# A change to a kernel

A Trainium2 kernel in raw Bass for eight cores. Each change is traced through the code before it is run; then its result is given, and at the end why.

## The inputs

From the reference program:

~~~python
kernel_name = 'mk_sandwich_d2_jaxref_1024_3e81e3'
~~~

The reference program's inputs, by name, type and shape, before any split over the cores:

~~~text
L0_attn_x: float32 [8, 4096, 1024]
L0_attn_gamma: float32 [1024]
L0_attn_w_qkv: float32 [3072, 1024]
L0_attn_w_out: float32 [1024, 1024]
L0_ffn_rhs: float32 [1024, 1024]
L1_attn_gamma: float32 [1024]
L1_attn_w_qkv: float32 [3072, 1024]
L1_attn_w_out: float32 [1024, 1024]
L1_ffn_qweights: int32 [6, 1024, 1024]
L1_ffn_scales: float32 [6, 1024, 64]
L1_ffn_biases: float32 [6, 1024]
L1_ffn_lora_a: float32 [6, 32, 1024]
L1_ffn_lora_b: float32 [6, 1024, 32]
L1_ffn_ln_gamma: float32 [3, 1024]
L1_ffn_ln_beta: float32 [3, 1024]
~~~

## The kernel

This version passes the check below. Parts that the changes do not touch are left out, as marked.

~~~python
import numpy as np
import ml_dtypes
import concourse.bass as bass
import concourse.mybir as mybir
from concourse.bass_utils import run_bass_kernel_spmd
F32 = mybir.dt.float32
BF16 = mybir.dt.bfloat16
I32 = mybir.dt.int32
AF = mybir.ActivationFunctionType
ALU = mybir.AluOpType
AX = mybir.AxisListType
BF = ml_dtypes.bfloat16
SEQ = 4096
D = 1024
NT = SEQ // 128
# ... lines 16 to 25 left out
class Prog:
# ... lines 27 to 56 left out
        self.vc = 0
# ... lines 58 to 64 left out
    def add(self, eng, fn, waits=(), inc=None, dma=False, chain=True):
# ... lines 66 to 73 left out
        for s, _ in ws:
# ... lines 75 to 79 left out
    def barrier(self):
        ws = [(s, self.c(s)) for s in self.counts if self.c(s) > 0]
        for eng in self.ENGINES:
            self.add(eng, _nop, waits=ws)
# ... lines 84 to 88 left out
                    def f(eng):
                        hw = {}
                        own = {}
                        for (e, fn, waits, incs, dma, chain) in steps:
                            if e != name:
                                continue
                            pend = []
                            if name != "tensor" and chain:
                                for (s, v) in own.items():
                                    if v > hw.get(s, 0):
                                        pend.append((s, v))
                                        hw[s] = v
                            for (s, v) in waits:
                                if v > hw.get(s, 0):
                                    pend.append((s, v))
                                    hw[s] = v
                            for (s, v) in pend[:-1]:
                                eng.wait_ge(self.sems[s], v)
                            inst = fn(eng)
                            if pend:
                                s, v = pend[-1]
                                inst._wait_ge(self.sems[s], v)
                            for (s, a) in incs:
                                inst.then_inc(self.sems[s], a)
                                if not dma:
                                    own[s] = own.get(s, 0) + a
# ... lines 115 to 131 left out
        self.epscol = A("epscol", [128, 1], F32)
        assert self.off <= nc.sbuf_top, f"SBUF over budget: {self.off}"
        self.ps2 = [nc.alloc_psum_tensor(f"pp{i}", [128, 1024], F32) for i in range(4)]
        self.pf = [self.ps2[i // 2][:, i % 2 * 512:(i % 2 + 1) * 512] for i in range(6)]
# ... lines 136 to 163 left out
    p.vc = p.c("vc")
def engine_queues(p):
    def PE(fn, *waits, inc=False):
        p.add("tensor", fn, waits=[w for w in waits if w], inc="mm" if inc else None)
        return ("mm", p.c("mm"))
    def DV(fn, *waits):
        return ("ve", p.add("vector", fn, waits=[w for w in waits if w], inc="ve"))
    def AC(fn, *waits):
        return ("ae", p.add("scalar", fn, waits=[w for w in waits if w], inc="ae", chain=False))
    def GP(fn, *waits):
        return ("ge", p.add("gpsimd", fn, waits=[w for w in waits if w], inc="ge"))
    def DMA(out, in_, sem, *waits):
        v = p.add("sync", lambda e: e.dma_start(out=out, in_=in_),
                  waits=[w for w in waits if w], inc=sem, dma=True, chain=False)
        return (sem, v)
    return PE, DV, AC, GP, DMA
def rsqrt_eps(DV, var, y, vh, t, *waits):
    DV(lambda e: e.tensor_scalar(vh, var, 1e-5, -0.5, ALU.add, ALU.mult), *waits)
    DV(lambda e: e.tensor_scalar(y.bitcast(I32), vh.bitcast(I32), -0.5, 519526879.0,
                                 ALU.mult, ALU.add))
    for _ in range(3):
        DV(lambda e: e.scalar_tensor_tensor(t, y, y, vh, ALU.mult, ALU.mult))
        tok = DV(lambda e: e.tensor_scalar(y, t, 1.5, y, ALU.add, ALU.mult))
    return tok
def quantise_rhs(p, M, S, io, free):
    rhsT, rhs, rrow, rq = io["rhsT"], io["rhs"], io["rrow"], io["rq"]
    PE, DV, AC, GP, DMA = engine_queues(p)
    rb_free = None
    for o in range(NF):
        for hf in (0, 1):
# ... lines 194 to 201 left out
    for k, c in ((0, S.rsc), (1, S.rin)):
        st = ("rr", p.add("sync", lambda e, k=k, c=c: e.dma_start(
            out=rrow[k].rearrange("(o p) -> p o", p=128), in_=c[:], allow_slow_non_contiguous=True),
            waits=[d], inc="rr", dma=True, chain=False))
# ... lines 206 to 218 left out
def fold_weights(p, M, S, io):
    qwT, scT, laN, lbT, wfold = (io[k] for k in ("qwT", "scT", "laN", "lbT", "wfold"))
    PE, DV, AC, GP, DMA = engine_queues(p)
# ... lines 222 to 228 left out
    q_free, s_free, o_free = [None] * 2, [None] * 2, [None] * 2
# ... lines 230 to 238 left out
    def dequant(n):
# ... lines 240 to 242 left out
        a = AC(lambda e: e.activation(qf, S.fqi[:, s, :], AF.Identity, bias=S.neg1[:],
                                      scale=1.0 / 7.5), d1, neg1_ok)
        s_free[s] = mul[n] = GP(lambda e: e.tensor_mul(qf, qf, S.fsc[:, s, :]), a, d2)
# ... lines 246 to 256 left out
        for hf in (0, 1):
# ... lines 258 to 273 left out
    for _ in range(4):
# ... lines 275 to 282 left out
def centre_biases(p, M, S, io, free):
    PE, DV, AC, GP, DMA = engine_queues(p)
    rb_free = None
    for i in range(3):
        for hf in (0, 1):
# ... lines 288 to 292 left out
        DV(lambda e: e.tensor_scalar(S.fws[:, 1:2], S.fws[:, 0:1], 1.0 / D, None, ALU.mult))
        DV(lambda e, i=i: e.tensor_scalar(M.bc[:, i, :], M.bcol[:, 2 * i, :], S.fws[:, 1:2], None,
                                          ALU.subtract), ("dc", p.dc))
class AttnMem:
    def __init__(self, nc, base):
# ... lines 298 to 300 left out
        def put(name, shape, dt, at=None):
            nonlocal off
            size = int(np.prod(shape[1:])) * {F32: 4, BF16: 2, I32: 4}[dt]
            o = off if at is None else at
            t = nc.alloc_sbuf_tensor_at("s_" + name, shape, dt, offset=o)
            if at is None:
                off += (size + 31) & ~31
            assert o + size <= self.end, (name, o + size, self.end)
            self.at[name] = o
            return t, o
        self.kT, okT = put("kT", [128, 8, 4096], BF16)
        self.v, ov = put("v", [128, 32, 1024], BF16)
        self.bst, _ = put("bst", [128, 2, 2, 6], F32)
        self.mv, _ = put("mv", [128, 2, 2], F32)
        self.r8, _ = put("r8", [128, 4], F32)
        self.y8, _ = put("y8", [128, 4], F32)
        self.t8, _ = put("t8", [128, 4], F32)
        self.cf, _ = put("cf", [128, 2, 2], F32)
        self.kmax, _ = put("kmax", [128, 8, 8], F32)
        self.qmax, _ = put("qmax", [128, 8, 8], F32)
        self.negM, _ = put("negM", [128, 8, 8], F32)
        self.gq, _ = put("gq", [128, 8], F32)
        self.sel, _ = put("sel", [128, 2, 128], BF16)
        self.rmx, _ = put("rmx", [128, 8], F32)
        self.rsc, _ = put("rsc", [128, 8], F32)
        self.rin, _ = put("rin", [128, 8], F32)
        self.eps, _ = put("eps", [128, 32], F32)
        self.fws, _ = put("fws", [128, 2], F32)
        self.neg1, _ = put("neg1", [128, 1], F32)
# ... lines 330 to 335 left out
        self.prep, opr = put("prep", [128, 2, 1024], BF16)
        self.sq, _ = put("sq", [128, 4, 512], BF16)
# ... lines 338 to 340 left out
        self.fqi, _ = put("fqi", [128, 2, 1024], I32, at=oxn)
        self.fqf, _ = put("fqf", [128, 2, 1024], F32, at=oxn)
        self.fsc, _ = put("fsc", [128, 2, 1024], F32, at=ox)
        self.fla, _ = put("fla", [32, 1024], BF16, at=ox + 8192)
        self.flb, _ = put("flb", [32, 1024], BF16, at=ox + 10240)
        self.fo, _ = put("fo", [128, 2, 1024], BF16, at=opr)
# ... lines 347 to 350 left out
        self.q, _ = put("q", [128, 2, 8, 512], BF16, at=oxn)
        self.feat, _ = put("feat", [128, 2, 8, 512], BF16, at=owk)
        self.probs, _ = put("probs", [128, 4, 1024], BF16, at=oq)
        self.dl, _ = put("dl", [128, 2, 1024], F32, at=oq)
        self.rb, _ = put("rb", [128, 512], F32, at=owv + 8192)
        self.ri, _ = put("ri", [128, 1024], F32, at=owv + 12288)
        self.rq, _ = put("rq", [128, 512], BF16, at=owv + 10240)
        self.y, _ = put("y", [128, 2, 1024], F32, at=opr)
        self.rcp, _ = put("rcp", [128, 2, 512], F32, at=owv)
        self.hi, _ = put("hi", [128, 512], BF16, at=owv + 4096)
        self.lo, _ = put("lo", [128, 512], BF16, at=owv + 5120)
        self.qb, _ = put("qb", [128, 1024], BF16, at=owv + 6144)
        pc = owv + 11264
        self.pst, _ = put("pst", [128, 2, 6], F32, at=pc)
        self.pmv, _ = put("pmv", [128, 2, 2], F32, at=pc + 64)
        self.pc, _ = put("pc", [128, 2, 8], F32, at=pc + 96)
def emit_attn(p, M, S, io, layer, made=None, side=None, side_A=None, q1=None, ahead=None):
    x_src, x_dst = io["x_src"], io["x_dst"]
    wqkvT, woutT, qspill = io["wqkvT"], io["woutT"], io["qspill"]
    gc = M.gcol[:, layer, :]
    PE, DV, AC, GP, DMA = engine_queues(p)
    pf = [t[:] for t in M.pf]
    DV(lambda e: e.memset(S.sel[:, 0, :], 1.0 / 32.0))
    sel_ok = DV(lambda e: e.memset(S.sel[:, 1, :], 1.0 / 128.0))
# ... lines 375 to 390 stand in the diff
            d = DV(lambda e, i=i: e.bn_aggr(S.mv[:, i, :], S.bst[:, i, :, :]))
        r8, y8, cf = S.r8, S.y8, S.cf
        AC(lambda e: e.activation(r8[:, 0:2], S.mv[:, :, 1], AF.Sqrt), d)
        a = AC(lambda e: e.activation(r8[:, 2:4], S.mv[:, :, 1], AF.Sqrt, bias=M.epscol[:]), d,
               ("vc", p.vc))
        DV(lambda e: e.reciprocal(y8[:, 0:2], r8[:, 2:4]), a)
        DV(lambda e: e.tensor_mul(r8[:, 0:2], r8[:, 0:2], y8[:, 0:2]))
        DV(lambda e: e.tensor_scalar(r8[:, 0:2], r8[:, 0:2], 32.0, 1e-12, ALU.mult, ALU.max))
        DV(lambda e: e.reciprocal(r8[:, 0:2], r8[:, 0:2]))
        DV(lambda e: e.scalar_tensor_tensor(cf[:, :, 1], r8[:, 0:2], 32.0, y8[:, 0:2], ALU.mult,
# ... lines 401 to 412 stand in the diff
        C, i, s = t // 4, t % 2, (t // 4) % 2
        for j in range(NF):
            tok = PE(lambda e, j=j, i=i: e.transpose(
                M.pb[i][:, j, :], S.prep[:, i, j * 128:(j + 1) * 128], M.ident_bf[:]),
                *((applied[t], pb_free[i], ("dc", p.dc)) if j == 0 else ()), inc=(j == NF - 1))
        prep_free[i] = tok
# ... lines 419 to 425 left out
    def load_w(m, off, tiles, *waits):
        for fi in tiles:
            w_in[m, fi] = DMA(stage(m, fi)[:], wqkvT[fi * 128:(fi + 1) * 128, off:off + D],
                              f"sw{m}{fi}", *waits)
    def cast_w(m, fi, eng):
        wb, g = ((S.wk, gc), (S.wq, S.gq), (S.wv, gc))[m]
        src = stage(m, fi)
        if eng == "v":
            tok = DV(lambda e: e.tensor_scalar(wb[:, fi, :], src[:], g[:, fi:fi + 1], None, ALU.mult),
                     w_in[m, fi], gq_ok)
        elif eng == "a":
            tok = AC(lambda e: e.activation(wb[:, fi, :], src[:], AF.Copy, scale=g[:, fi:fi + 1]),
                     w_in[m, fi], gq_ok)
        else:
            tok = GP(lambda e: e.tensor_scalar(wb[:, fi, :], src[:], g[:, fi:fi + 1], 0.0, ALU.mult,
                                               ALU.add), w_in[m, fi], gq_ok)
# ... lines 442 to 448 stand in the diff
        transposes(0)
        transposes(1)
        load_w(1, 0, range(8))
        prep_stats(2)
        transposes(2)
        transposes(3)
# ... lines 455 to 469 left out
    def load_q(qt):
        q_in[qt] = DMA(S.q[:, qt % 2, :, :], qspill[qt], f"sq{qt % 2}", q_free[qt % 2], q_store[qt])
    def load_wo(tiles, *waits):
        for fi in tiles:
            wo_in[fi] = DMA(S.wost[fi][:], woutT[fi * 128:(fi + 1) * 128, :], f"sw0{fi}", *waits)
    def centre_wo(fi, wq_free):
        for hf in (0, 1):
            DV(lambda e, hf=hf: e.bn_stats(
                S.bst[:, 0, hf, :], S.wost[fi][:, hf * 512:(hf + 1) * 512]), wo_in[fi])
        DV(lambda e: e.bn_aggr(S.mv[:, 0, :], S.bst[:, 0, :, :]))
        return DV(lambda e: e.tensor_scalar(
            S.wo[:, fi, :], S.wost[fi][:], S.mv[:, 0, 0:1], None, ALU.subtract), wq_free)
    def guards():
        for C in range(1, NQ):
            DV(lambda e, C=C: e.tensor_max(S.kmax[:, :, C], S.kmax[:, :, C], S.kmax[:, :, C - 1]))
        DV(lambda e: e.tensor_scalar(S.negM[:], S.qmax[:], -0.5 * C1, None, ALU.mult))
        return DV(lambda e: e.scalar_tensor_tensor(S.negM[:], S.kmax[:], -0.5 / C1, S.negM[:],
                                                   ALU.mult, ALU.add))
    for C in range(NQ):
# ... lines 489 to 493 left out
        def norm(i):
            nonlocal nn
            b = nn % 2
            mv = PE(lambda e, i=i, b=b: e.matmul(pf[4 + b], M.ones128[:], S.sq[:, i % 4, :],
                                                 start=True, stop=True, skip_group_check=True),
                    sq_tok[i], nrm_free[b], ("vc", p.vc), inc=True)
            sq_free[i % 4] = mv
            dst = S.kmax if i < 8 else S.qmax
            nrm_free[b] = DV(lambda e, i=i, b=b, C=C: e.reduce_max(
                dst[:, i % 8, C:C + 1], pf[4 + b], axis=AX.X), mv)
            nn += 1
        for g in range(24):
# ... lines 506 to 509 left out
            for fi in range(NF):
                if g < 16:
                    fn = lambda e, b=b, fi=fi, o=o, wb=wb, xn=xn: e.matmul(
                        pf[b], wb[:, fi, o * 128:(o + 1) * 128], xn[:, fi, :],
                        start=(fi == 0), stop=(fi == NF - 1))
                else:
                    tt, hf = o // 2, o % 2
                    fn = lambda e, b=b, fi=fi, tt=tt, hf=hf, xn=xn: e.matmul(
                        pf[b], xn[:, fi, tt * 128:(tt + 1) * 128],
# ... lines 519 to 521 left out
            if g < 8:
                ev = AC(lambda e, o=o, b=b, C=C: e.activation(
                    S.kT[:, o, C * 512:(C + 1) * 512], pf[b], AF.Copy), tok, kt_free if C == NQ - 1 else None,
                    *(cast_all if C else ()))
                sq_tok[g] = GP(lambda e, o=o, C=C: e.tensor_mul(
# ... lines 527 to 586 left out
    for _ in extra:
        pass
    if side_A:
        done = [(s, p.c(s)) for s in ("ve", "fo0", "fo1")]
        for eng in ("sync", "vector", "gpsimd"):
            p.add(eng, _nop, waits=done)
# ... lines 593 to 599 left out
    PO = [M.pb32[0][:], M.pb32[1][:]]
    st = {"rs": nrm_free[0], "misc": nrm_free[1], "hl": None}
    s_free = [(grp_free[0], grp_free[1]), (grp_free[2], grp_free[3])]
    po_free = [pb_free[0], pb_free[1]]
# ... lines 604 to 627 left out
        tok = AC(lambda e, b=b, w=w, sl=sl, h=h, qt=qt: e.activation(
            S.probs[:, sl, 0:w], PS[b][:, 0:w], AF.Exp, bias=S.negM[:, h, qt:qt + 1], scale=1.0),
            s_tok[i], negM_ok, probs_free[sl])
        s_free[b] = (tok,)
# ... lines 632 to 637 left out
    def emit_AV(i, ready):
        qt, h, pr = steps[i]
        po, sl = PO[h % 2], i % 4
# ... lines 641 to 688 left out
    xb_in, xb_free = {}, [wo_ok] * 3
    x_free_A = list(x_free)
# ... lines 691 to 695 left out
    def out_group(qt, n):
        tt, hf = n // 2, n % 2
# ... lines 698 to 706 left out
        st["misc"] = DV(lambda e: e.tensor_copy(S.y[:, ys, hf * 512:(hf + 1) * 512], MISC), y_free[ys])
        if hf == 1:
            ag = aggregate(t)
            queue(t, (4, lambda: scale_of(t, ag)), (6, lambda: residual(t, S.y[:, ys, :])))
            if q1 is not None:
                stats, root, centre, scale, integers = quantise(t, S.x[:, t % 3, :], x_done)
                queue(t, (8, stats), (10, centre), (12, root), (14, scale), (18, integers))
# ... lines 714 to 722 left out
    def aggregate(t):
        return DV(lambda e: e.bn_aggr(S.mv[:, t % 2, :], S.bst[:, t % 2, :, :]), st.get(("r", t % 2)))
    def rsqrt(out, tmp, var, tok):
        l = AC(lambda e: e.activation(tmp, var, AF.Ln, bias=M.epscol[:]), tok, ("vc", p.vc))
        return AC(lambda e: e.activation(out, tmp, AF.Exp, scale=-0.5), l)
    def scale_of(t, ag):
        i = t % 2
        st["r", i] = rsqrt(S.y8[:, i:i + 1], S.t8[:, i:i + 1], S.mv[:, i, 1:2], ag)
    def residual(t, src):
        i, b = t % 2, t % 3
        st["x", i] = r = DV(lambda e: e.scalar_tensor_tensor(
            S.x[:, b, :], src, S.y8[:, i:i + 1], S.x[:, b, :], ALU.mult, ALU.add), xb_in[t],
            st["r", i])
        xb_free[b] = x_done[t] = DMA(x_dst[t * 128:(t + 1) * 128, :], S.x[:, b, :], f"so{b}", r)
        if q1 is None and t + 3 < NT:
            load_xb(t + 3)
    def quantise(t, d, d_free):
# ... lines 740 to 742 left out
        xs = S.x[:, b, :]
        def stats():
            for hf in (0, 1):
                DV(lambda e, hf=hf: e.bn_stats(S.pst[:, hf, :], xs[:, hf * 512:(hf + 1) * 512]))
            st["a", i] = DV(lambda e: e.bn_aggr(S.pmv[:, i, :], S.pst[:]), st.get(("s", i)))
        def root():
            st["s", i] = rsqrt(c[1], c[2], var, st["a", i])
        def centre():
            DV(lambda e: e.tensor_scalar(d, xs, mean, None, ALU.subtract), d_free.get(t))
            DV(lambda e: e.tensor_reduce(c[0], d, AX.X, ALU.max, apply_absolute_value=True))
        def scale():
            DV(lambda e: e.tensor_scalar(c[3], c[0], c[1], 1e-12, ALU.mult, ALU.max), st["s", i])
            DV(lambda e: e.reciprocal(c[4], c[3]))
            DV(lambda e: e.scalar_tensor_tensor(c[5], c[4], 127.0, c[1], ALU.mult, ALU.mult))
            DV(lambda e: e.scalar_tensor_tensor(S.eps[:, t:t + 1], c[4], 127.0 * 127.0 * 1e-5, c[4],
                                                ALU.mult, ALU.mult))
            st["t", i] = DV(lambda e: e.tensor_scalar(d, d, c[5], MAGIC, ALU.mult, ALU.add))
        def integers():
            if 12 <= t < NT - 4:
                a = DV(lambda e: e.tensor_scalar(S.qb[:], d, -MAGIC, None, ALU.add), q_done.get(t - 1))
            else:
                a = AC(lambda e: e.activation(S.qb[:], d, AF.Copy, bias=-MAGIC), st["t", i],
                       q_done.get(t - 1), wo_ok)
            st["n", i] = xb_free[b] = a
            x_free_A[b] = x_done[t]
            q_done[t] = DMA(q1[t], S.qb[:], "qb", a)
            if t + 3 < NT:
                load_xb(t + 3)
        return stats, root, centre, scale, integers
    def last_tiles():
        qt, rest = NQ - 1, None
        for tt in range(4):
            t, P = qt * 4 + tt, M.ps2[tt % 2]
            for hf in (0, 1):
                for fi in range(NF):
                    tok = PE(lambda e, fi=fi, tt=tt, hf=hf, P=P: e.matmul(
                        P[:, hf * 512:(hf + 1) * 512], S.feat[:, qt % 2, fi, tt * 128:(tt + 1) * 128],
                        S.wo[:, fi, hf * 512:(hf + 1) * 512], start=(fi == 0), stop=(fi == NF - 1),
                        skip_group_check=True),
                        *((st["feat", qt], *s_free[tt % 2], wo_ok) if fi == 0 else ()),
                        inc=(fi == NF - 1))
                DV(lambda e, hf=hf, P=P, tt=tt: e.bn_stats(S.bst[:, tt % 2, hf, :],
                                                           P[:, hf * 512:(hf + 1) * 512]), tok)
            scale_of(t, aggregate(t))
            if rest:
                for f in rest:
# ... lines 789 to 794 stand in the diff
                root()
        if rest:
            for f in rest:
                f()
    N = len(steps)
    more = side(p, M, S, io, (A_mm, wo_ok)) if side else iter(())
    emit_S(0)
# ... lines 802 to 806 left out
    for i in range(N):
# ... lines 808 to 817 left out
        if pr % 2 == 1:
            rs = emit_RS(i, [ready[i - 1], ready[i]])
        while todo and todo[0][0] <= i:
            todo.pop(0)[1]()
        if pr == 2 * qt + 1:
            totals, divide = head_end(qt, h, av, rs)
# ... lines 824 to 827 left out
        if ahead and qt == NQ - 1 and h == 6 and pr == 0:
            for _ in more:
                pass
            ahead.send(last_S[qt - 1])
        run_later(i)
        if out_q and i >= next_out and st["misc"] and may_start(*out_q[0]):
            per = max(1, (2 * qt + 2) * H // 9)
            assert out_q[0][0] == qt - 1
            out_group(*out_q.pop(0))
            next_out = (next_out if next_out > i - per else i) + per
    for _, f in todo:
        f()
    assert not out_q
    run_later(now + 18)
# ... lines 842 to 848 stand in the diff
        def put(name, shape, dt, at):
            return nc.alloc_sbuf_tensor_at("m_" + name, shape, dt, offset=at)
        k = S.at["kT"]
        self.x = put("x", [128, 10, 1024], F32, k)
        self.y = put("y", [128, 2, 1024], F32, k + 49152)
        self.rs = put("rs", [128, 1024], F32, k + 57344)
# ... lines 855 to 867 left out
        self.cf, self.nb = col("cf", [128, 2]), col("nb", [128, 2])
# ... lines 869 to 872 left out
        self.qT = put("qT", [128, 2, 8, 128], BF16, S.at["sq"])
def emit_mid(p, M, S, Z, io):
    x_src, x_dst, wqkvT = io["x_src"], io["x_dst"], io["wqkvT"]
    PE, DV, AC, GP, DMA = engine_queues(p)
    ident = M.ident_bf[:]
    TRQ = M.pb
    TRX = [b.bitcast(BF16).rearrange("p (a b) -> p a b", b=128) for b in M.pf[4:6]]
    NB = NT // 2
    x_in, q_tok, qT_tok, y_tok, x2_tok, xn_tok, rdy = {}, {}, {}, {}, {}, {}, {}
    def X(t):
        return Z.x[:, t % 10, :]
    def load_x(t):
        x_in[t] = DMA(X(t), x_src[t * 128:(t + 1) * 128, :], f"mx{t % 10}", F["x"][t % 10],
                      F["xs"][t % 10], hand["x"][t])
    def load_q(t):
        q_tok[t] = DMA(Z.q[:, t % 4, :], io["q1"][t], f"mq{t % 4}", F["q"][t % 4],
                        hand["q"][t])
    free = yield
    w_ok = [DMA(Z.w[:, 0:4, :], io["rq"][0:4].rearrange("j p o -> p j o"), "mw0", free,
                ("rq", p.c("rq")))]
    hand = yield
    F = {"x": [hand["S"]] * 10, "xs": [None] * 10, "q": [hand["AV"]] * 4}
    for t in range(4):
        load_q(t)
    w_ok.append(DMA(Z.w[:, 4:8, :], io["rq"][4:8].rearrange("j p o -> p j o"), "mw1", hand["S"]))
# ... lines 898 to 907 stand in the diff
    w_in = {}
    def load_w(n):
        m, fi = wlist[n]
        off = (D, 0, 2 * D)[m]
        w_in[n] = DMA(S.x[:, n % 3, :], wqkvT[fi * 128:(fi + 1) * 128, off:off + D], f"sx{n % 3}",
                      *F["st"][n % 3])
    def cast_w(n):
        m, fi = wlist[n]
        wb, g = ((S.wk, gc), (S.wq, S.gq[:]), (S.wv, gc))[m]
        F["st"][n % 3] = (GP(lambda e: e.tensor_scalar(
            wb[:, fi, :], S.x[:, n % 3, :], g[:, fi:fi + 1], 0.0, ALU.mult, ALU.add),
            w_in[n], gq_ok, *(after["all"] if n == 0 else ())),)
        if n + 3 < 24:
            load_w(n + 3)
    def Q(t):
        i = t % 2
        for j in range(NF):
            tok = PE(lambda e, j=j: e.transpose(TRQ[i][:, j, :], Z.q[:, t % 4, j * 128:(j + 1) * 128],
                                                ident),
                     *((q_tok[t], F["trq"][i], ("dc", p.dc)) if j == 0 else ()), inc=(j == NF - 1))
        F["q"][t % 4] = tok
        if t + 4 < NT:
            load_q(t + 4)
        if t < 2:
            ev = AC(lambda e: e.activation(Z.qT[:, i, :, :], TRQ[i], AF.Copy), tok)
# ... lines 933 to 938 stand in the diff
        for hf in (0, 1):
            for j in range(NF):
                tok = PE(lambda e, j=j, hf=hf: e.matmul(
                    M.ps2[i][:, hf * 512:(hf + 1) * 512], Z.qT[:, i, j, :],
                    Z.w[:, j, hf * 512:(hf + 1) * 512], start=(j == 0), stop=(j == NF - 1)),
                    *((qT_tok[t], *w_ok, F["ps"][i]) if j == 0 else ()), inc=(j == NF - 1))
        F["qT"][i] = g_tok[t] = tok
    def Y(t):
        i = t % 2
        y = F["ps"][i] = DV(lambda e: e.scalar_tensor_tensor(
            Z.y[:, i, :], M.ps2[i][:], 1.0, Z.rs[:], ALU.mult, ALU.mult,
            accum_out=Z.sum[:, 0, i:i + 1]), g_tok[t], rs_ok, F["y"][i])
        y_tok[t] = rdy["jk"] = AC(lambda e: e.activation(
            Z.junk[:], Z.y[:, i, :], AF.Square, accum_out=Z.ssq[:, i:i + 1]), y, rdy.get("e1"),
            rdy.get("jk"))
    def E1(n):
        DV(lambda e: e.tensor_scalar(Z.m1[:], Z.sum[:, 0, :], 1.0 / D, None, ALU.mult))
        DV(lambda e: e.tensor_mul(Z.v1[:], Z.m1[:], Z.m1[:]))
        DV(lambda e: e.scalar_tensor_tensor(Z.v1[:], Z.ssq[:], 1.0 / D, Z.v1[:], ALU.mult,
                                            ALU.subtract), y_tok[2 * n + 1])
        d = rdy["e1"] = DV(lambda e: e.tensor_add(Z.v1[:], Z.v1[:], S.eps[:, 2 * n:2 * n + 2]))
        rdy["s1"] = AC(lambda e: e.activation(Z.s1[:], Z.v1[:], AF.Sqrt), d)
    def E2(n):
        DV(lambda e: e.reciprocal(Z.r1[:], Z.s1[:]), rdy["s1"], rdy.get("z"))
        d = DV(lambda e: e.scalar_tensor_tensor(Z.nb1[:], Z.m1[:], -1.0, Z.r1[:], ALU.mult, ALU.mult))
        for i in (0, 1):
            t = 2 * n + i
            a = rdy["z"] = AC(lambda e, i=i: e.activation(
                Z.y[:, i, :], Z.y[:, i, :], AF.Identity, bias=Z.nb1[:, i:i + 1],
                scale=Z.r1[:, i:i + 1]), d)
            x2_tok[t] = F["y"][i] = GP(lambda e, t=t, i=i: e.tensor_add(X(t), X(t), Z.y[:, i, :]),
                                       a, x_in[t])
            F["xs"][t % 10] = DMA(x_dst[t * 128:(t + 1) * 128, :], X(t), f"mo{t % 10}", x2_tok[t])
    def L1(n):
        for i in (0, 1):
            t = 2 * n + i
            for hf in (0, 1):
                DV(lambda e, t=t, hf=hf: e.bn_stats(Z.bs2[:, hf, :], X(t)[:, hf * 512:hf * 512 + 512]),
                   x2_tok[t])
            d = DV(lambda e, i=i: e.bn_aggr(Z.mv2[:, i, :], Z.bs2[:]), rdy.get("sv"))
        AC(lambda e: e.activation(Z.sv[:], Z.mv2[:, :, 1], AF.Sqrt), d, rdy.get("l1"))
        rdy["sv"] = AC(lambda e: e.activation(Z.sve[:], Z.mv2[:, :, 1], AF.Sqrt, bias=M.epscol[:]))
    def L2(n):
        DV(lambda e: e.reciprocal(Z.sve[:], Z.sve[:]), rdy["sv"])
        DV(lambda e: e.tensor_mul(Z.l2[:], Z.sv[:], Z.sve[:]))
        rdy["l1"] = DV(lambda e: e.tensor_scalar(Z.l2[:], Z.l2[:], 32.0, 1e-12, ALU.mult, ALU.max))
        DV(lambda e: e.reciprocal(Z.l2[:], Z.l2[:]))
        DV(lambda e: e.scalar_tensor_tensor(Z.cf[:], Z.l2[:], 32.0, Z.sve[:], ALU.mult, ALU.mult),
           rdy.get("xn"))
        d = rdy["l1"] = DV(lambda e: e.scalar_tensor_tensor(Z.nb[:], Z.mv2[:, :, 0], -1.0, Z.cf[:],
                                                            ALU.mult, ALU.mult))
        for i in (0, 1):
            t = 2 * n + i
            xn_tok[t] = F["x"][t % 10] = rdy["xn"] = AC(lambda e, t=t, i=i: e.activation(
                S.prep[:, i, :], X(t), AF.Identity, bias=Z.nb[:, i:i + 1], scale=Z.cf[:, i:i + 1]),
                d, F["prep"][i])
            if t + 10 < NT:
                load_x(t + 10)
    def T(t):
        i = t % 2
        for j in range(NF):
            tok = PE(lambda e, j=j: e.transpose(TRX[i][:, j, :], S.prep[:, i, j * 128:(j + 1) * 128],
                                                ident),
                     *((xn_tok[t], F["trx"][i], ("dc", p.dc)) if j == 0 else ()), inc=(j == NF - 1))
        F["prep"][i] = tok
        F["trx"][i] = AC(lambda e: e.activation(
            Z.xn[t // 4][:, :, t % 4 * 128:(t % 4 + 1) * 128], TRX[i], AF.Copy), tok,
            g_tok[NT - 1] if t // 4 == NQ - 1 else None)
    for n in range(3):
        load_w(n)
    nw = 0
    for g in range(NB + 2):
# ... lines 1011 to 1017 stand in the diff
            E2(e)
        if g < NB:
            G(2 * g)
            G(2 * g + 1)
        if 0 <= l < NB:
            L1(l)
            L2(l)
        if g < NB:
            Y(2 * g)
            Y(2 * g + 1)
        if 0 <= l < NB:
            T(2 * l)
            T(2 * l + 1)
        for _ in range(2):
# ... lines 1032 to 1034 left out
    yield
class FfnMem:
    def __init__(self, nc, base):
        off = (base + 31) & ~31
        end = nc.sbuf_top
        def put(name, shape, dt, at=None):
            nonlocal off
            size = int(np.prod(shape[1:])) * {F32: 4, BF16: 2, I32: 4}[dt]
            o = off if at is None else at
            t = nc.alloc_sbuf_tensor_at("f_" + name, shape, dt, offset=o)
            if at is None:
                off += (size + 31) & ~31
            assert o + size <= end, (name, o + size, end)
            return t, o
# ... lines 1049 to 1051 left out
        self.xp, _ = put("xp", [128, 2, 1024], F32)
        self.prep, _ = put("prep", [128, 4, 1024], BF16)
        self.r, _ = put("r", [128, 2, 512], F32)
        self.u, _ = put("u", [128, 2, 512], BF16)
        self.sq, _ = put("sq", [128, 5, 512], BF16)
        self.yf, oyf = put("yf", [128, 2, 1024], F32)
        self.xf, _ = put("xf", [128, 2, 1024], F32)
        self.b5f, _ = put("b5f", [64, 1024], F32, at=oyf)
        self.b5, _ = put("b5", [64, 1024], BF16)
# ... lines 1061 to 1067 stand in the diff
def emit_f1(p, M, F, io):
    wfold, brow, x_src, x_dst = io["wfold"], io["brow"], io["x_src"], io["x_dst"]
    PE, DV, AC, GP, DMA = engine_queues(p)
    pf = M.pf
    ident = M.ident_bf[:]
    ST, TR = M.pb32[1], M.pb[0]
# ... lines 1074 to 1080 stand in the diff
    xp_in, xf_in, stats, prepped = {}, {}, {}, {}
    def load_xp(t):
        b = t % 2
        xp_in[t] = DMA(F.xp[:, b, :], x_src[t * 128:(t + 1) * 128, :], f"fx{b}", S["xp_free"][b])
    def pro_stats(t):
        b, k = t % 2, t % 4
        xs, cf = F.xp[:, b, :], F.cf[:, b, :]
        for hf in (0, 1):
            DV(lambda e, hf=hf: e.bn_stats(F.bsp[:, hf, :], xs[:, hf * 512:(hf + 1) * 512]),
               xp_in[t])
        DV(lambda e: e.bn_aggr(F.mp[:], F.bsp[:]))
        rsqrt_eps(DV, F.mp[:, 1:2], cf[:, 0:1], cf[:, 2:3], cf[:, 3:4], prepped.get(t - 2))
        stats[t] = DV(lambda e: e.scalar_tensor_tensor(cf[:, 1:2], F.mp[:, 0:1], -1.0, cf[:, 0:1],
                                                       ALU.mult, ALU.mult))
    def pro_apply(t):
        b, k = t % 2, t % 4
        xs, cf = F.xp[:, b, :], F.cf[:, b, :]
        prepped[t] = S["xp_free"][b] = AC(lambda e: e.activation(
            F.prep[:, k, :], xs, AF.Identity, bias=cf[:, 1:2], scale=cf[:, 0:1]), stats[t],
            S["prep_free"][k])
        if t + 2 < NT:
            load_xp(t + 2)
    def pro_transpose(t):
        g, k = t // 4, t % 4
        for j in range(NF):
            tok = PE(lambda e, j=j: e.transpose(TR[:, j, :], F.prep[:, k, j * 128:(j + 1) * 128],
# ... lines 1107 to 1111 left out
        h_ready[g] = S["tr_free"] = AC(lambda e: e.activation(
# ... lines 1113 to 1118 left out
    def stat(oc, sq):
        k, s = sq
        t = PE(lambda e: e.matmul(ST, M.ones128[:], F.sq[:, k, :], start=(oc == 0),
                                  stop=(oc == NF - 1), skip_group_check=True),
               s, *((S["st_free"], ("vc", p.vc)) if oc == 0 else ()), inc=True)
        S["sq_free"][k] = t
        return t
    def Y1(g, blk, hook):
        i, hb, yb = 2 * blk, h_buf[g], g % 4
        sqt = []
        for oc in range(NF):
            b = bank()
            for j in range(NF):
                tok = PE(lambda e, j=j, oc=oc, b=b: e.matmul(
                    pf[b], F.w[i][:, j, oc * 128:(oc + 1) * 128], F.h[hb][:, j, :],
                    start=(j == 0), stop=(j == NF - 1)),
                    *((h_ready[g], w_ready[i], S["m_free"][b]) if j == 0 else ()),
                    inc=(j == NF - 1))
            ev = S["m_free"][b] = AC(lambda e, oc=oc, b=b: e.activation(
                F.yg[yb][:, oc, :], pf[b], AF.Identity, bias=M.bc[:, blk, oc:oc + 1]),
# ... lines 1139 to 1141 left out
            sqt.append((k, GP(lambda e, oc=oc, k=k: e.tensor_mul(
# ... lines 1143 to 1148 left out
        rs = F.r[:, k, :]
        def norm():
            for o in range(NF - 3, NF):
                t = stat(o, sqt[o])
            S["st_free"] = a = AC(lambda e: e.activation(
                rs, ST, AF.Sqrt, bias=M.epscol[:], scale=1.0 / D), t, S["r_free"][k], ("vc", p.vc))
            DV(lambda e: e.reciprocal(rs, rs), a)
        def act(ocs):
            for oc in ocs:
                n = S["nu"] % 2
                S["nu"] += 1
                d = DV(lambda e, oc=oc, n=n: e.tensor_mul(F.u[:, n, :], F.yg[yb][:, oc, :], rs),
                       S["u_free"][n])
                g_ready[g] = S["u_free"][n] = AC(lambda e, oc=oc, n=n: e.activation(
                    F.yg[yb][:, oc, :], F.u[:, n, :], AF.Gelu, bias=M.lbcol[:, blk, oc:oc + 1],
                    scale=M.lgcol[:, blk, oc:oc + 1]), d, ("dc", p.dc))
# ... lines 1165 to 1167 left out
    def Y2(g, blk, hook):
        i, hb, yb = 2 * blk + 1, h_buf[g], g % 4
        for oc in range(NF):
            b = bank()
            for j in range(NF):
                tok = PE(lambda e, j=j, oc=oc, b=b: e.matmul(
                    pf[b], F.w[i][:, j, oc * 128:(oc + 1) * 128], F.yg[yb][:, j, :],
                    start=(j == 0), stop=(j == NF - 1)),
                    *((g_ready[g], w_ready[i], S["m_free"][b]) if j == 0 else ()),
                    inc=(j == NF - 1))
            S["m_free"][b] = DV(lambda e, oc=oc, b=b: e.scalar_tensor_tensor(
                F.h[hb][:, oc, :], pf[b], M.bcol[:, i, oc:oc + 1], F.h[hb][:, oc, :],
                ALU.add, ALU.add), tok, h_used[g], ("dc", p.dc))
            hook(oc)
        h_ready[g] = S["m_free"][b]
        S["yg_free"][yb] = tok
# ... lines 1184 to 1189 stand in the diff
            t, k = g * 4 + tt, tt % 2
            cols = slice(tt * 128, (tt + 1) * 128)
            bs = []
            for hf in (0, 1):
                b = bank()
                bs.append(b)
                for j in range(NF):
                    PE(lambda e, j=j, b=b, hf=hf: e.matmul(
                        pf[b], F.yg[yb][:, j, cols], F.w[5][:, j, hf * 512:(hf + 1) * 512],
                        start=(j == 0), stop=False, skip_group_check=True),
                        *((g_ready[g], w_ready[5], S["m_free"][b], h_ready[g]) if j == 0 else ()))
                PE(lambda e, b=b, hf=hf: e.matmul(
                    pf[b], F.s32[:], F.b5[:, hf * 512:(hf + 1) * 512], start=False, stop=False,
                    skip_group_check=True), b5_ok)
                for c in range(4):
                    tok = PE(lambda e, c=c, b=b, hf=hf: e.matmul(
                        pf[b][:, c * 128:(c + 1) * 128], F.h[hb][:, hf * 4 + c, cols], ident,
# ... lines 1207 to 1232 stand in the diff
    load_xp(1)
    def load_w(i):
        w_ready[i] = DMA(F.w[i][:], wfold[i], f"fw{i}")
    load_w(0)
    DV(lambda e: e.memset(F.s32[:], 1.0 / 32.0))
    plan = {u: {oc: [] for oc in range(NF)} for u in range(48)}
# ... lines 1239 to 1252 left out
    b5_in = DMA(F.b5f[:], brow[5:6, :].broadcast_to([64, D]), "fb5")
# ... lines 1254 to 1260 left out
    b5_ok = DV(lambda e: e.tensor_sub(F.b5[32:64, :], F.b5f[32:64, :], F.b5[32:64, :]))
    load_xf(0)
    load_xf(1)
# ... lines 1264 to 1268 left out
    for u, (kind, g, blk) in enumerate(units):
        def hook(oc, u=u):
            for fn in plan[u][oc]:
                fn()
        if kind == 1:
            for oc, fns in Y1(g, blk, hook).items():
                plan[u + 1][oc] = fns + plan[u + 1][oc]
        elif blk < 2:
            Y2(g, blk, hook)
        else:
            Y2_last(g, hook)
def _new_prog():
    nc = bass.Bass("TRN2", target_bir_lowering=False, dynamic_dma_scratch_size=512)
    p = Prog(nc)
    p.probs_gate_g = [None, None]
    M = Mem(nc)
    return nc, p, M
def _finish(p):
    p.add("sync", _nop, waits=[(s, p.c(s)) for s in ("do0", "do1")])
    p.emit()
def build_fused_program():
    nc, p, M = _new_prog()
    S = AttnMem(nc, M.off)
# ... lines 1292 to 1303 left out
    brow = nc.dram_tensor("brow", [6, D], F32, kind="ExternalInput").ap()
# ... lines 1305 to 1308 left out
    q1 = nc.dram_tensor("q1", [NT, 128, D], BF16, kind="Internal").ap()
    wfold = nc.dram_tensor("wfold", [6, 128, 8, D], BF16, kind="Internal").ap()
# ... lines 1311 to 1317 left out
    io = dict(base, x_src=x, x_dst=xbuf, wqkvT=wqkvT0, woutT=woutT0, rhsT=rhsT, rhs=rhs)
    Z = MidMem(nc, S)
    mid = emit_mid(p, M, S, Z, dict(base, x_src=xbuf, x_dst=xbuf, wqkvT=wqkvT1))
    next(mid)
    mid.send(emit_attn(p, M, S, io, 0, side=quantise_rhs, q1=q1, ahead=mid))
    p.barrier()
    io = dict(base, x_src=xbuf, x_dst=xbuf, wqkvT=wqkvT1, woutT=woutT1, qwT=qwT, scT=scT,
              laN=laN, lbT=lbT, brow=brow, wfold=wfold)
    emit_attn(p, M, S, io, 1, Z.xn, side_A=fold_weights, side=centre_biases)
    p.barrier()
    io = dict(base, x_src=xbuf, x_dst=out, brow=brow, wfold=wfold)
# ... lines 1329 to 1352 left out
def kernel(**inputs):
    ins = {k: np.asarray(v) for k, v in inputs.items()}
    w = _layout_weights(ins)
    xs = [np.ascontiguousarray(ins["L0_attn_x"][b]) for b in range(8)]
    cores = list(range(8))
    nc = build_fused_program()
    in_maps = [dict(w, x=xs[b]) for b in range(8)]
    res = run_bass_kernel_spmd(nc, in_maps, core_ids=cores)
    return np.stack([res.results[b]["out"] for b in range(8)], axis=0)
~~~

## The check

Each version is built for the chip and then run in the instruction-level simulator with its race detector on. The run must end, and the outputs must be finite and agree with the reference within bounds. A version can fail by a data race, a semaphore race, a deadlock, NaN or inf, wrong values, a read of memory that it has not written, or a refusal by the build. The simulator fills memory that was never written with NaN and refuses most reads of bytes that still belong to an earlier tile. The race detector takes semaphore waits and drains, with what follows from them, as order. Queue order serves between TensorE's matmuls and transposes, except in the row-tile case below; on another engine it does not order a compute instruction's write after an earlier compute instruction's read, whatever the distance. It also counts as data races, when nothing orders them, two engines on one PSUM bank and 32-partition quadrant, reads included; two matmuls from different row tiles of one tiling mode into one bank and quadrant; and two Pool instructions in which different Q7 cores both read or both write the same 16 partitions, the cores being counted from each operand's start partition. A wait on an engine's compute instruction covers its earlier compute instructions. Most reads of SBUF or PSUM bytes last written under another tensor's name are refused, padding included.

## Change 1, to the kernel above

~~~diff
--- before.py
+++ after.py
@@ -375,16 +375,19 @@
     gq_ok = DV(lambda e: e.tensor_scalar(S.gq[:], gc, SCALE_ATTN, None, ALU.mult), ("dc", p.dc))
     x_free = [None, None, None]
     x_in = {}
+    def X(t):
+        return S.dl[:, 0, :] if t == 3 else S.x[:, t % 3, :]
     def load_x(t):
         b = t % 3
-        x_in[t] = DMA(S.x[:, b, :], x_src[t * 128:(t + 1) * 128, :], f"sx{b}", x_free[b])
+        x_in[t] = DMA(X(t), x_src[t * 128:(t + 1) * 128, :], "sx3" if t == 3 else f"sx{b}",
+                      x_free[b] if t != 3 else None)
     prep_free = [None, None]
     pb_free = [None, None]
     xnT_free = [None, None]
     applied = {}
     def prep_stats(t0):
         for i in (0, 1):
-            xs = S.x[:, (t0 + i) % 3, :]
+            xs = X(t0 + i)
             for hf in (0, 1):
                 DV(lambda e, xs=xs, i=i, hf=hf: e.bn_stats(
                     S.bst[:, i, hf, :], xs[:, hf * 512:(hf + 1) * 512]), x_in[t0 + i])
@@ -401,12 +404,12 @@
                                             ALU.mult))
         for i in (0, 1):
             t, b = t0 + i, (t0 + i) % 3
-            tok = DV(lambda e, i=i, b=b: e.tensor_scalar(
-                S.prep[:, i, :], S.x[:, b, :], S.mv[:, i, 0:1], cf[:, i, 1:2],
+            tok = DV(lambda e, i=i, t=t: e.tensor_scalar(
+                S.prep[:, i, :], X(t), S.mv[:, i, 0:1], cf[:, i, 1:2],
                 ALU.subtract, ALU.mult), prep_free[i])
             x_free[b] = tok
             applied[t] = tok
-            if t + 3 < NT:
+            if 0 < t < NT - 3:
                 load_x(t + 3)
     xn_ready = {}
     def transposes(t):
@@ -442,7 +445,7 @@
         w_ok[m][tok[0]] = tok[1]
     w_ok = [{}, {}, {}]
     if made is None:
-        for t in range(3):
+        for t in range(4):
             load_x(t)
         load_w(0, D, range(8))
         prep_stats(0)
@@ -789,6 +792,8 @@
                     f()
             residual(t, P[:])
             s_free[tt % 2] = (st["x", t % 2],)
+            if ahead and tt == 1:
+                ahead.send(po_free)
             if q1 is not None:
                 stats, root, *rest = quantise(t, S.dl[:, tt % 2, :], {t: st.get(("n", t % 2))})
                 stats()
@@ -842,7 +847,7 @@
     if ahead:
         ahead.send({"S": last_S[NQ - 1], "AV": av, "x": x_done, "q": q_done})
     last_tiles()
-    return {"xb": [(xb_free[b], x_free_A[b]) for b in range(3)], "ps": [s_free[0][0], s_free[1][0]], "po": po_free, "rs": st["rs"],
+    return {"xb": [(xb_free[b], x_free_A[b]) for b in range(3)], "ps": [s_free[0][0], s_free[1][0]], "rs": st["rs"],
             "misc": st["misc"], "all": [(n, p.c(n)) for n in ("mm", "ve", "ae", "qb", "rq") if p.c(n)]}
 class MidMem:
     def __init__(self, nc, S):
@@ -898,10 +903,6 @@
     rs_ok = DMA(Z.rs[:], io["rrow"][0:1, :].broadcast_to([128, D]), "mr", hand["S"], ("rr", p.c("rr")))
     for t in range(10):
         load_x(t)
-    after = yield
-    F.update({"y": [None] * 2, "qT": [None] * 2, "trq": list(after["po"]),
-              "trx": [after["rs"], after["misc"]], "ps": list(after["ps"]), "prep": [None] * 2,
-              "st": list(after["xb"])})
     gc = M.gcol[:, 1, :]
     gq_ok = DV(lambda e: e.tensor_scalar(S.gq[:], gc, SCALE_ATTN, None, ALU.mult), ("dc", p.dc))
     wlist = [(m, fi) for m in range(3) for fi in range(NF)]
@@ -933,6 +934,12 @@
         else:
             ev = DV(lambda e: e.tensor_copy(Z.qT[:, i, :, :], TRQ[i]), tok, F["qT"][i])
         qT_tok[t] = F["trq"][i] = ev
+    F.update({"qT": [None] * 2, "trq": list((yield))})
+    for t in range(2):
+        Q(t)
+    after = yield
+    F.update({"y": [None] * 2, "trx": [after["rs"], after["misc"]], "ps": list(after["ps"]), "prep": [None] * 2,
+              "st": list(after["xb"])})
     g_tok = {}
     def G(t):
         i = t % 2
@@ -1011,7 +1018,7 @@
         e, l = g - 1, g - 2
         if 0 <= e < NB:
             E1(e)
-        if g < NB:
+        if 0 < g < NB:
             Q(2 * g)
             Q(2 * g + 1)
         if 0 <= e < NB:
@@ -1061,7 +1068,7 @@
         self.s32, _ = put("s32", [64, 128], BF16)
         self.bst, _ = put("bst", [128, 2, 6], F32)
         self.bsp, _ = put("bsp", [128, 2, 6], F32)
-        self.mv, _ = put("mv", [128, 2], F32)
+        self.mvf, _ = put("mvf", [128, 2, 2], F32)
         self.mp, _ = put("mp", [128, 2], F32)
         self.cf, _ = put("cf", [128, 2, 4], F32)
         self.rr, _ = put("rr", [128, 2, 4], F32)
@@ -1074,7 +1081,7 @@
     S = {"h_free": [None] * 6, "prep_free": [None] * 4, "xp_free": [None] * 2, "tr_free": None,
          "m_free": [None] * 6, "nm": 0, "nsq": 0, "nu": 0,
          "yg_free": [None] * 4, "sq_free": [None] * 5, "st_free": None, "r_free": [None] * 2,
-         "u_free": [None] * 2, "yf_free": [None] * 2, "xf_free": [None] * 2}
+         "finish": None, "root": [None] * 2, "rr_free": [None] * 2, "u_free": [None] * 2, "yf_free": [None] * 2, "xf_free": [None] * 2}
     h_buf = {g: g for g in range(6)}
     h_buf.update({6: 0, 7: 1})
     h_ready, h_used, g_ready, w_ready = {}, {}, {}, {}
@@ -1184,6 +1191,10 @@
     def load_xf(t):
         b = t % 2
         xf_in[t] = DMA(F.xf[:, b, :], x_src[t * 128:(t + 1) * 128, :], f"fr{b}", S["xf_free"][b])
+    def finish():
+        f, S["finish"] = S["finish"], None
+        if f:
+            f()
     def Y2_last(g, hook):
         hb, yb = h_buf[g], g % 4
         def tile(tt):
@@ -1207,26 +1218,34 @@
                         start=False, stop=(c == 3), skip_group_check=True), inc=(c == 3))
                 DV(lambda e, b=b, hf=hf: e.bn_stats(F.bst[:, hf, :], pf[b]), tok)
                 if hf == 0:
+                    finish()
                     hook(2 * tt)
-            rr = F.rr[:, k, :]
-            DV(lambda e: e.bn_aggr(F.mv[:], F.bst[:]))
-            rsqrt_eps(DV, F.mv[:, 1:2], rr[:, 0:1], rr[:, 2:3], rr[:, 3:4], S["yf_free"][k])
-            d = DV(lambda e: e.scalar_tensor_tensor(rr[:, 1:2], F.mv[:, 0:1], -1.0, rr[:, 0:1],
-                                                    ALU.mult, ALU.mult))
-            for hf, b in enumerate(bs):
-                a = S["m_free"][b] = AC(lambda e, b=b, hf=hf: e.activation(
-                    F.yf[:, k, hf * 512:(hf + 1) * 512], pf[b], AF.Identity, bias=rr[:, 1:2],
-                    scale=rr[:, 0:1]), d, S["yf_free"][k], b5_ok)
-            xb = t % 2
-            o = S["yf_free"][k] = GP(lambda e: e.tensor_add(
-                F.xf[:, xb, :], F.xf[:, xb, :], F.yf[:, k, :]), a, xf_in[t])
-            S["xf_free"][xb] = DMA(x_dst[t * 128:(t + 1) * 128, :], F.xf[:, xb, :], f"do{xb}", o)
-            if t + 2 < NT:
-                load_xf(t + 2)
+            rr, xs = F.rr[:, k, :], F.xf[:, k, :]
+            d = DV(lambda e: e.bn_aggr(F.mvf[:, k, :], F.bst[:]), S["root"][k])
+            S["root"][k] = r = AC(lambda e: e.activation(
+                rr[:, 2:3], F.mvf[:, k, 1:2], AF.Sqrt, bias=M.epscol[:]), d, S["rr_free"][k],
+                ("vc", p.vc))
+            def residual():
+                DV(lambda e: e.reciprocal(rr[:, 0:1], rr[:, 2:3]), r)
+                d = DV(lambda e: e.scalar_tensor_tensor(rr[:, 1:2], F.mvf[:, k, 0:1], -1.0, rr[:, 0:1],
+                                                        ALU.mult, ALU.mult))
+                a = AC(lambda e: e.activation(F.yf[:, k, :], xs, AF.Identity, bias=rr[:, 1:2]), d,
+                       xf_in[t], S["yf_free"][k], b5_ok)
+                for hf, b in enumerate(bs):
+                    o = S["m_free"][b] = DV(lambda e, b=b, hf=hf: e.scalar_tensor_tensor(
+                        F.yf[:, k, hf * 512:(hf + 1) * 512], pf[b], rr[:, 0:1],
+                        F.yf[:, k, hf * 512:(hf + 1) * 512], ALU.mult, ALU.add), a)
+                S["rr_free"][k], S["xf_free"][k] = o, a
+                S["yf_free"][k] = DMA(x_dst[t * 128:(t + 1) * 128, :], F.yf[:, k, :], f"do{k}", o)
+                if t + 2 < NT:
+                    load_xf(t + 2)
+            S["finish"] = residual
             hook(2 * tt + 1)
             return tok
         for tt in range(4):
             tok = tile(tt)
+        if g % 4 == 3:
+            finish()
         S["yg_free"][yb] = tok
         S["h_free"][hb] = tok
     load_xp(0)
~~~

### Trace

1. The hunks, in order.
- emit_attn loads: tile 3 goes to `S.dl[:, 0, :]` under a new semaphore `sx3`. `X(t)` replaces `S.x[:, t % 3, :]`, and the reload condition becomes `0 < t < NT - 3`.
- The opening loop loads 4 tiles.
- last_tiles sends `po_free` to the generator at tt == 1, and the returned dict loses "po".
- emit_mid: `after = yield` moves down, past `gq_ok`. A new yield supplies `trq`, and Q(0) and Q(1) are emitted there; the loop uses `0 < g < NB`.
- FfnMem: `mv` [128,2] becomes `mvf` [128,2,2]. The dict gains "finish", "root" and "rr_free".
- Y2_last: rstd comes from an ACT Sqrt. The rest of each tile is deferred to `finish()` in the next tile, with ACT writing x+bias into `yf`, two DVE ops adding the PSUM halves, and a store from `yf`.

2. x slots. Loads 0, 1, 2 go to slots 0, 1, 2, and load 3 to dl with no wait. t=0 issues nothing. t=1 loads 4 into slot 1 behind `x_free[1]`, and t=2 loads 5. t=3 has b=0 and sets `x_free[0]` to its own apply, which follows tile 0's apply on DVE; load 6 waits on it. The last trip is t=28, which loads 31, as before. Each tile is loaded once, and `prep_stats(2)` waits `x_in[3]`, the `sx3` count of 16. The lambda binds `t=t`. Values are right.

3. Bytes of dl. It sits at `oq`, shared with `probs`; the line defining `oq` is left out. dl[:, 0] is 4 KiB. If `oq` lay inside wq, could cast_w(1, 0) overwrite tile 3 before `prep_stats(2)` has read it? The cast waits only `w_in[m, fi], gq_ok`. `load_w(1, 0, range(8))` carries no wait of its own and is issued before `prep_stats(2)`. On DVE the cast is held by the chain on earlier vector increments. On ACT it is safe if an earlier ACT instruction waited for tile 3's transposes. On Pool something else must have waited. The engine and place of those casts and the stage addresses are left out. The printed lines show no fault here, but leave a real doubt.

4. Generator protocol. `next(mid)` stops at `free = yield`. The send at h == 6 reaches `hand = yield`. The dict send runs the loads and `gq_ok`, then stops at `list((yield))`. The tt == 1 send supplies po_free, emits Q(0) and Q(1), and stops at `after`. The final send carries the return value. Counts match. Layer 1 has `ahead` None.

5. Names read by Q at that point: `q_tok[0..3]` come from load_q, `F["q"]` and `hand["q"]` exist, and `F["qT"]` and `F["trq"]` are set in the update. load_q(4) and load_q(5) wait the PE tokens just made. Q(0)'s first transpose waits its DMA, po_free and dc. The DMA is ahead on sync and depends on q_done of early tiles, so no cycle forms. `y`, `trx`, `ps`, `prep` and `st` are first used after the last update.

6. `gq_ok` now writes S.gq before last_tiles. Its readers are the layer 0 casts, whose products fed the QKV matmuls that the attention phase waits on. No printed later layer 0 code reads it.

7. Z.qT is at `S.at["sq"]`. prep is 4096 bytes and sq 4096 bytes right behind it, while `S.y` is 8192 bytes at `opr`. So Z.qT lies on S.y[:, 1, :]. Does the earlier ACT eviction overtake the last `residual(t, S.y[:, ys, :])` on DVE? `run_later(now + 18)` flushes those before last_tiles, whose residuals use `P[:]`. In last_tiles, ACT's Ln waits `aggregate(t)`, a DVE token later than those reads, and the evictions come after it on ACT, a strict FIFO by the Trainium skill's tensor engine page. The earlier waits of tt=0 and tt=1 therefore cover them. PE's old sq reads precede the transposes whose token ACT waits. This closes.

8. PSUM for Q. TRQ is M.pb, also the PO banks, guarded by the same po_free tokens as before. last_tiles works in `M.ps2[0]` and `M.ps2[1]`. Moving Q earlier gives no new shared bank among the printed accesses.

9. Y2_last statistics. t = 4g+tt, so t % 2 equals k. bn_aggr writes mvf[:, k] after `S["root"][k]`, the Sqrt that read it two tiles ago; the DVE read of mvf[:, k, 0:1] is chained. Sqrt writes rr[2:3] after `rr_free[k]`, the last DVE op of tile t-2, which follows that tile's reciprocal. DVE's write of rr[:, 1:2] follows ACT's bias read of t-2, since that tile's DVE op waited `a`. The single `bst` is rewritten only by chained DVE ops.

10. Deferred part. The reciprocal waits `r`. ACT's Identity waits d, `xf_in[t]`, `yf_free[k]` (the store of t-2) and b5_ok, which guards `b5f` under yf. Each DVE op waits `a`, takes one PSUM input and an SBUF one, all from partition 0, and writes yf in place element for element. The VectorE limit of one PSUM tensor input, stated on the Trainium skill's PSUM page, is kept. The store waits `o` of hf 1, covering hf 0. `xf_free[k] = a` is xf's only reader now, so load_xf(t+2) is guarded. Semaphores fr{k} and do{k} have one DMA in flight, each waited before the next. The algebra gives pf·rstd + x − mean·rstd, as before. epscol's value is in a left-out line, but other norms use it the same way.

11. Banks. With six banks, a tile starting at bank 0 uses 0 and 1, the next 2 and 3, then 4 and 5, then 0 again. m_free for 0 and 1 is set by finish in the second tile after its hf 0, before the fourth tile asks. At a unit's end for g = 0, finish is left pending. Would a Y1 then take banks 0 and 1 with a stale m_free? It would only if a Y1 or Y2 unit came between. Y1's norm and act go into `plan[u + 1]`, so Y1 and Y2 of one g cannot adjoin. `yg` has four buffers, and the flush at `g % 4 == 3` suits four last units in a row. The unit order is left out; runs of four make it safe.

12. Closures: each tile call has its own rr, xs, bs, r, k and t; residual's d, a and o are local. finish clears before calling. The last unit, g = 7, flushes, so `_finish` counts every do0 and do1 store. mvf takes 16 bytes inside the same 32-byte slot.

13. Weighing. No printed line shows a fault. The riskiest new access is tile 3 in dl, with the line defining `oq` left out. Second is the pending finish, closed by `if g % 4 == 3` if the last units adjoin. Should the change fail, an unordered access in dl is likeliest. The forecast is a pass.

Verdict before the run: it passes the check (chance of passing: 72 in 100).

### Result

The version passed the check.

## Why change 1 passed

A near version failed with a semaphore race:

~~~text
SemaphoreRace: DVE (I-1093) waits for semaphore $103 sx0 >= 16, which can be met by SP (I-199) (incremented it to 16) and also by SP (I-202) (incremented it to 32): on hardware the wait may pass after either.
~~~

From that version to this one:

~~~diff
--- before.py
+++ after.py
@@ -380,5 +380,6 @@
     def load_x(t):
         b = t % 3
-        x_in[t] = DMA(X(t), x_src[t * 128:(t + 1) * 128, :], f"sx{b}", x_free[b])
+        x_in[t] = DMA(X(t), x_src[t * 128:(t + 1) * 128, :], "sx3" if t == 3 else f"sx{b}",
+                      x_free[b] if t != 3 else None)
     prep_free = [None, None]
     pb_free = [None, None]
@@ -1068,5 +1069,4 @@
         self.bst, _ = put("bst", [128, 2, 6], F32)
         self.bsp, _ = put("bsp", [128, 2, 6], F32)
-        self.mv, _ = put("mv", [128, 2], F32)
         self.mvf, _ = put("mvf", [128, 2, 2], F32)
         self.mp, _ = put("mp", [128, 2], F32)
@@ -1229,5 +1229,5 @@
                 DV(lambda e: e.reciprocal(rr[:, 0:1], rr[:, 2:3]), r)
                 d = DV(lambda e: e.scalar_tensor_tensor(rr[:, 1:2], F.mvf[:, k, 0:1], -1.0, rr[:, 0:1],
-                                                        ALU.mult, ALU.mult), S["yf_free"][k])
+                                                        ALU.mult, ALU.mult))
                 a = AC(lambda e: e.activation(F.yf[:, k, :], xs, AF.Identity, bias=rr[:, 1:2]), d,
                        xf_in[t], S["yf_free"][k], b5_ok)
@@ -1245,4 +1245,6 @@
         for tt in range(4):
             tok = tile(tt)
+        if g % 4 == 3:
+            finish()
         S["yg_free"][yb] = tok
         S["h_free"][hb] = tok
@@ -1295,5 +1297,4 @@
         else:
             Y2_last(g, hook)
-    finish()
 def _new_prog():
     nc = bass.Bass("TRN2", target_bir_lowering=False, dynamic_dma_scratch_size=512)
~~~

The place most easily broken is the load of tile 3. It is one of four loads that `for t in range(4):` issues before any tile is consumed, and by `b = t % 3` it shares index 0 with tile 0. Here it has its own buffer, `S.dl[:, 0, :]`, and its own semaphore: `"sx3" if t == 3 else f"sx{b}"`.

In the near version the line was `f"sx{b}", x_free[b]`, with `x_free[0]` still None. Tiles 0 and 3 therefore both raised sx0 with nothing between them. The message says so: the DVE wait for `sx0 >= 16` can be met by SP I-199 (to 16) and by SP I-202 (to 32). These are likely the loads of tiles 0 and 3, and the waiter likely tile 0's first `bn_stats`. The rule comes from the message. The DMA page gives the reason: a DMA's 16 counts come from engines that finish independently, so two DMAs in flight on one semaphore can fill each other's count.

With `sx3`, each of sx0, sx1, sx2 has one load in flight: load 6 waits `x_free[0]`, set by tile 3's apply, which follows tile 0's on DVE.

The near version also flushed `finish()` once, after the loop over the units; here `if g % 4 == 3:` does it. What the old place would have done is not run alone.

On a chip. No chip run of this version is shown, and a pass in the simulator leaves that open.

The trace in hindsight. The forecast was right. Step 2 decided it for the loads, with `sx3` named in step 1, though step 2 argued values and slots and did not spell out that sx0 would otherwise have two loads in flight. Step 10 made that one-in-flight check only for fr{k} and do{k}.

Steps 3 and 11 rested on left-out lines: the address `oq` with the engine and place of the wq casts, and the unit order. The pass settles both doubts for the simulator: no unordered access in dl, and no bank taken with a stale `m_free`. Step 9's fear-free reading of `mvf` and step 10's of `yf` held too.

To carry over. When a prefetch is deepened by one tile without a wait, and each tile is waited for by its own count, check that the extra DMA gets its own semaphore as well as its own buffer, since two unordered DMAs on one semaphore make the wait for the first count of 16 ambiguous.
